# A change to a kernel

A Trainium2 kernel in Tile. Each change is traced through the code before it is run; then its result is given, and at the end why.

## The kernel

This version passes the check below.

~~~python
from contextlib import ExitStack
import concourse.bass as bass
import concourse.tile as tile
from concourse import mybir
from concourse.masks import make_identity
from concourse._compat import with_exitstack
FP = mybir.dt.float32
I32 = mybir.dt.int32
AF = mybir.ActivationFunctionType
ALU = mybir.AluOpType
AX = mybir.AxisListType
PSUM = bass.MemoryType.PSUM
DRAM = bass.MemoryType.DRAM
PE = mybir.EngineType.PE
DVE = mybir.EngineType.DVE
P = 128
LN_EPS = 1e-5
L2_EPS = 1e-12
@with_exitstack
def titans_moe_kernel(
    ctx: ExitStack,
    tc: tile.TileContext,
    x, Wq, Wk, Wv, conv_q, conv_k, conv_v, W_init, ln_gamma, ln_beta, Wg, Wo,
    Wr, br, W1, b1, g1, be1, W2, b2,
    out,
):
    nc = tc.nc
    B, L, D = x.shape
    N = B * L
    H = W_init.shape[1]
    DK = W_init.shape[2]
    E = Wr.shape[1]
    KS = conv_q.shape[1]
    HALO = KS - 1
    BLK = 512
    NB = N // BLK
    BPB = L // BLK
    NC = BLK // P
    NTT = N // P
    HH = H // 2
    NS = (2 * N + E * (P - 1)) // P
    xf = x.rearrange("b l d -> (b l) d")
    of = out.rearrange("b l d -> (b l) d")
    SPLIT = 12
    LANES = 3
    const = ctx.enter_context(tc.tile_pool(name="const", bufs=1))
    keep = ctx.enter_context(tc.tile_pool(name="keep", bufs=1))
    stp = ctx.enter_context(tc.tile_pool(name="stp", bufs=2))
    dram = ctx.enter_context(tc.tile_pool(name="dram", bufs=1, space=DRAM))
    pmm = ctx.enter_context(tc.tile_pool(name="pmm", bufs=6, space=PSUM))
    po = ctx.enter_context(tc.tile_pool(name="po", bufs=1, space=PSUM))
    pst = ctx.enter_context(tc.tile_pool(name="pst", bufs=1, space=PSUM))
    def bank():
        return pmm.tile([P, BLK], FP, name="mm")
    RW = D + 1
    xn_d = dram.tile([N, D], FP, name="xn_d")
    NQ = -(-NS // LANES)
    xs_d = dram.tile([P * NQ * LANES, RW], FP, name="xs_d")
    y_d = dram.tile([2 * N + LANES * P, D], FP, name="y_d")
    res_d = dram.tile([SPLIT * BLK, D], FP, name="res_d")
    XB = 2 * BLK
    LATE = (NB - SPLIT) * XB
    SCR = NB * XB
    WSZ = E * 2 * D
    BIG = max(LATE + 2 * WSZ + E * D, SCR + 10 * XB)
    big = keep.tile([P, BIG], FP, name="big")
    SCRN = BIG - SCR
    assert SPLIT % BPB == 0
    scr = big[:, SCR:]
    TAIL = SCRN - 4 * BLK
    osq, sqq = (
        scr[:, TAIL + z * 2 * BLK : TAIL + (z + 1) * 2 * BLK].rearrange(
            "p (o t) -> p o t", o=2
        )
        for z in range(2)
    )
    def at(off, n):
        return big[:, off : off + n]
    def block_at(i):
        return (i - SPLIT) * XB if i >= SPLIT else LATE + i * XB
    xnT = [at(block_at(i), XB).rearrange("p (a t) -> p a t", a=2) for i in range(NB)]
    w1 = at(LATE, WSZ).rearrange("p (e k) -> p e k", e=E)
    w2 = at(LATE + WSZ, WSZ).rearrange("p (e k) -> p e k", e=E)
    b1b = at(LATE + 2 * WSZ, E * D).rearrange("p (e k) -> p e k", e=E)
    def load_w(w, src, j, n, eng):
        es = slice(j * n, (j + 1) * n)
        eng.dma_start(
            out=w[:, es, :].rearrange("p e (a o) -> p e a o", a=2),
            in_=src[es].rearrange("e (a p) o -> p e a o", p=P),
        )
    def load_b1(j):
        es = bass.ts(j, E // 2)
        nc.sync.dma_start(
            out=b1b[:, es, :].rearrange("p e o -> p (e o)"),
            in_=b1[es].rearrange("e o -> (e o)").partition_broadcast(P),
        )
    ident = const.tile([P, P], FP, name="ident")
    make_identity(nc, ident)
    nhalf = const.tile([P, NC], FP, name="nhalf")
    nc.gpsimd.memset(nhalf, -0.5)
    row_i = const.tile([P, NTT, 2], I32, name="row_i")
    nc.gpsimd.iota(row_i, pattern=[[2 * P, NTT], [1, 2]], base=0, channel_multiplier=2)
    pos_i = const.tile([P, 2, NTT], I32, name="pos_i")
    wts = const.tile([P, 2, NTT], FP, name="wts")
    et_i = const.tile([1, NS], I32, name="et_i")
    g1T = const.tile([P, E, 4], FP, name="g1T")
    wr = const.tile([P, 2, E], FP, name="wr")
    brT = const.tile([E, 1], FP, name="brT")
    wT = {}
    def load_weight(n, w, eng):
        j = len(wT)
        wl = at(block_at(NB - 1 - j // 2) + j % 2 * 2 * D, 2 * D).rearrange(
            "p (o i) -> p o i", o=2
        )
        wT[n] = const.tile([P, 2, D], FP, name=f"w{n}T")
        eng.dma_start(out=wl, in_=w.rearrange("(o p) i -> p o i", p=P))
        return wl
    def turn_weight(n, wl):
        pw = bank()
        for a in range(2):
            for o in range(2):
                nc.tensor.transpose(
                    pw[:, a * D + o * P : a * D + (o + 1) * P],
                    wl[:, o, bass.ts(a, P)], ident,
                )
        nc.scalar.copy(wT[n].rearrange("p a o -> p (a o)"), pw)
    cw = {n: const.tile([P, 2, KS], FP, name=f"c{n}") for n in "kqv"}
    bd = const.tile([P, P], FP, name="bd")
    nc.gpsimd.memset(bd, 1.0)
    bd3 = bd.rearrange("p (h d) -> p h d", d=DK)
    nc.gpsimd.affine_select(
        out=bd3, in_=bd3, pattern=[[-DK, HH], [0, DK]], compare_op=ALU.is_ge,
        fill=0.0, base=0, channel_multiplier=1,
    )
    nc.gpsimd.affine_select(
        out=bd3, in_=bd3, pattern=[[DK, HH], [0, DK]], compare_op=ALU.is_ge,
        fill=0.0, base=DK - 1, channel_multiplier=-1,
    )
    cz = const.tile([P, P], FP, name="cz")
    nc.gpsimd.memset(cz, 1.0)
    nc.gpsimd.affine_select(
        out=cz, in_=cz, pattern=[[1, P]], compare_op=ALU.is_ge,
        fill=0.0, base=0, channel_multiplier=-1,
    )
    ex = const.tile([P, NC, 2, P], FP, name="ex")
    exf = ex.rearrange("p c o q -> p (c o q)")
    nc.gpsimd.memset(exf, 1.0)
    ex3 = exf.rearrange("p (c h d) -> p c h d", c=NC, d=DK)
    nc.gpsimd.affine_select(
        out=ex3, in_=ex3, pattern=[[-32, NC], [-1, H], [0, DK]],
        compare_op=ALU.is_equal, fill=0.0, base=0, channel_multiplier=1,
    )
    tiny = const.tile([P, 1], FP, name="tiny")
    nc.gpsimd.memset(tiny, LN_EPS * L2_EPS)
    tiny2 = const.tile([P, 1], FP, name="tiny2")
    nc.gpsimd.memset(tiny2, L2_EPS)
    s0c = const.tile([P, 2, DK], FP, name="s0c")
    s0 = const.tile([P, 2, P], FP, name="s0")
    gb = const.tile([P, 2], FP, name="gb")
    def load_small():
        for n, w in (("k", conv_k), ("v", conv_v), ("q", conv_q)):
            nc.scalar.dma_start(out=cw[n], in_=w.rearrange("(a p) j -> p a j", p=P))
        nc.scalar.dma_start(
            out=s0c, in_=W_init[0].rearrange("(o h) k v -> (h k) o v", o=2)
        )
        for j, w in enumerate((ln_gamma, ln_beta)):
            for h in range(HH):
                nc.sync.dma_start(
                    out=gb[bass.ts(h, DK), j : j + 1],
                    in_=w.rearrange("(d o) -> d o", o=1),
                )
    hm = const.tile([P, HH], FP, name="hm")
    par = const.tile([P, 2], FP, name="par")
    cen = const.tile([P, P], FP, name="cen")
    hv = const.tile([P, 2, 2, 32], FP, name="hv")
    nc.gpsimd.memset(hv, 0.0)
    NVZ = 2
    vzs = [const.tile([P, 2 * H * 32], FP, name=f"vz{r}") for r in range(NVZ)]
    for t in vzs:
        nc.gpsimd.memset(t, 0.0)
    halo = {n: const.tile([P, 2, HALO], FP, name=f"halo_{n}") for n in "kqv"}
    for t in halo.values():
        nc.gpsimd.memset(t, 0.0)
    czb = cz.unsqueeze(1).to_broadcast([P, 4, P])
    bdb = bd.unsqueeze(1).to_broadcast([P, 2, P])
    def more_constants():
        for n in "kqv":
            nc.vector.tensor_scalar(
                cw[n][:, :, KS - 1], cw[n][:, :, KS - 1], 1.0, None, ALU.add
            )
        nc.vector.tensor_copy(hm, bd3[:, :, 0])
        nc.vector.tensor_reduce(par, hm.rearrange("p (r j) -> p j r", j=2), AX.X, ALU.add)
        nc.vector.scalar_tensor_tensor(cen, bd, -1.0 / DK, ident, ALU.mult, ALU.add)
        for o in range(2):
            for z, f in enumerate((1.0 / DK, LN_EPS)):
                nc.vector.tensor_scalar(
                    hv[:, z, o, bass.ts(o, HH)], hm, f, None, ALU.mult
                )
        s0m = const.tile([P, 2], FP, name="s0m")
        nc.vector.tensor_reduce(s0m, s0c, AX.X, ALU.add)
        nc.vector.scalar_tensor_tensor(
            s0c, s0m.unsqueeze(2).to_broadcast([P, 2, DK]), -1.0 / DK, s0c,
            ALU.mult, ALU.add,
        )
        for o in range(2):
            nc.vector.tensor_tensor(
                s0[:, o, :].rearrange("p (h d) -> p h d", d=DK), bd3,
                s0c[:, o, :].unsqueeze(1).to_broadcast([P, HH, DK]), ALU.mult,
            )
    TE = NTT * E
    logit = scr[:, 0:TE].rearrange("p (t e) -> p t e", e=E)
    XT = NC * D
    assert TE + 4 * XT + 2 * BLK <= SCRN
    def ln_load(i):
        o_ = TE + (i % 2) * 2 * XT
        xt = scr[:, o_ : o_ + XT].rearrange("p (c d) -> p c d", c=NC)
        nc.sync.dma_start(
            out=xt, in_=xf[bass.ts(i, BLK), :].rearrange("(c p) d -> p c d", p=P)
        )
    def ln(i, sp):
        rows = bass.ts(i, BLK)
        o_ = TE + (i % 2) * 2 * XT
        xt = scr[:, o_ : o_ + XT].rearrange("p (c d) -> p c d", c=NC)
        xn = scr[:, o_ + XT : o_ + 2 * XT].rearrange("p (c d) -> p c d", c=NC)
        o_ = TE + 4 * XT + (i % 2) * BLK
        lgT = scr[0:E, o_ : o_ + BLK]
        st = sp.tile([P, NC, 6], FP, name="st")
        mv = sp.tile([P, NC, 2], FP, name="mv")
        for c in range(NC):
            nc.vector.bn_stats(st[:, c, :], xt[:, c, :])
            nc.vector.bn_aggr(mv[:, c, :], st[:, c, :])
        ve = sp.tile([P, NC], FP, name="ve")
        nc.vector.tensor_scalar(ve, mv[:, :, 1], LN_EPS, None, ALU.add)
        rs = sp.tile([P, NC], FP, name="rs")
        nc.gpsimd.tensor_tensor(rs, ve, nhalf, ALU.pow)
        mr = sp.tile([P, NC], FP, name="mr")
        nc.vector.scalar_tensor_tensor(mr, mv[:, :, 0], -1.0, rs, ALU.mult, ALU.mult)
        for c in range(NC):
            nc.scalar.activation(
                xn[:, c, :], xt[:, c, :], AF.Identity,
                bias=mr[:, c : c + 1], scale=rs[:, c : c + 1],
            )
        nc.scalar.dma_start(
            out=xn_d[rows, :].rearrange("(c p) d -> p c d", p=P), in_=xn
        )
        if i + 2 < NB:
            ln_load(i + 2)
        for a in range(2):
            pt = bank()
            for c in range(NC):
                nc.tensor.transpose(
                    pt[:, bass.ts(c, P)], xn[:, c, bass.ts(a, P)], ident
                )
            nc.scalar.copy(xnT[i][:, a, :], pt)
        pl = bank()
        for a in range(2):
            nc.tensor.matmul(
                pl[0:E, :], wr[:, a, :], xnT[i][:, a, :], start=(a == 0), stop=(a == 1)
            )
        nc.scalar.activation(lgT, pl[0:E, :], AF.Identity, bias=brT)
        pt = bank()
        for c in range(NC):
            nc.tensor.transpose(
                pt[:, bass.ts(c, E)], lgT[:, bass.ts(c, P)], ident[:E, :E]
            )
        nc.vector.tensor_copy(
            logit[:, bass.ts(i, NC), :],
            pt[:, 0 : NC * E].rearrange("p (c e) -> p c e", e=E),
        )
    def routing(qp):
        room = {"at": TE, "end": 7 * TE}
        def take(n):
            o_ = room["at"]
            room["at"] += n
            assert room["at"] <= room["end"]
            return scr[:, o_ : o_ + n]
        def big_():
            return take(TE).rearrange("p (t e) -> p t e", e=E)
        t, l2, sa, tot = big_(), big_(), big_(), big_()
        oh = [big_(), big_()]
        room["end"] = TAIL
        def small():
            return take(NTT)
        def over_e(t):
            return t.unsqueeze(2).to_broadcast([P, NTT, E])
        iom = take(E)
        nc.gpsimd.iota(
            iom, pattern=[[1, E]], base=-E, channel_multiplier=0,
            allow_small_or_imprecise_dtypes=True,
        )
        iomb = iom.unsqueeze(1).to_broadcast([P, NTT, E])
        ones = take(P)
        nc.gpsimd.memset(ones, 1.0)
        tri = take(P)
        nc.gpsimd.affine_select(
            out=tri, in_=ones, pattern=[[1, P]], compare_op=ALU.is_gt,
            fill=0.0, base=0, channel_multiplier=-1,
        )
        io64 = take(NTT)
        nc.gpsimd.iota(
            io64, pattern=[[P, NTT]], base=0, channel_multiplier=0,
            allow_small_or_imprecise_dtypes=True,
        )
        ios = take(NS)[0:1, :]
        nc.gpsimd.iota(
            ios, pattern=[[1, NS]], base=0, channel_multiplier=0,
            allow_small_or_imprecise_dtypes=True,
        )
        def first_max(src, k):
            m = small()
            nc.vector.tensor_reduce(m, src, AX.X, ALU.max)
            yield
            nc.vector.tensor_tensor(t, src, over_e(m), ALU.is_equal)
            yield
            nc.vector.tensor_tensor(t, t, iomb, ALU.mult)
            yield
            ix = small()
            nc.vector.tensor_reduce(ix, t, AX.X, ALU.min)
            yield
            nc.vector.tensor_tensor(oh[k], iomb, over_e(ix), ALU.is_equal)
            yield
            return m
        m1 = yield from first_max(logit, 0)
        nc.vector.scalar_tensor_tensor(l2, oh[0], -3.0e38, logit, ALU.mult, ALU.add)
        yield
        m2 = yield from first_max(l2, 1)
        msk = l2
        nc.vector.tensor_tensor(msk, oh[0], oh[1], ALU.add)
        hb = NTT // 2
        for j in range(2):
            pt = bank()
            nc.tensor.matmul(
                pt, ones, msk[:, bass.ts(j, hb), :], start=True, stop=True
            )
            nc.scalar.copy(
                tot[:, bass.ts(j, hb), :], pt.rearrange("p (t e) -> p t e", e=E)
            )
        yield
        def scan(src, n, mk):
            cur, s, r = src, 1, 0
            while s < n:
                nxt = mk(r)
                nc.vector.tensor_copy(nxt[:, 0:s], cur[:, 0:s])
                nc.vector.tensor_tensor(
                    nxt[:, s:n], cur[:, s:n], cur[:, 0 : n - s], ALU.add
                )
                yield
                cur, s, r = nxt, 2 * s, r + 1
            return cur
        inc = yield from scan(tot, NTT, lambda r: (sa, t)[r % 2])
        cnt = take(E)
        nc.vector.tensor_copy(cnt, inc[:, NTT - 1, :])
        pos = sa
        nc.vector.tensor_tensor(pos, inc, tot, ALU.subtract)
        yield
        for j in range(2):
            pt = bank()
            nc.tensor.matmul(pt, tri, msk[:, bass.ts(j, hb), :], start=True, stop=True)
            nc.vector.tensor_tensor(
                pos[:, bass.ts(j, hb), :], pos[:, bass.ts(j, hb), :],
                pt.rearrange("p (t e) -> p t e", e=E), ALU.add,
            )
        yield
        cmpt = tot.rearrange("p t e -> p (t e)").rearrange("p (e t) -> p e t", e=E)
        nc.vector.tensor_tensor(
            cmpt, cnt.unsqueeze(2).to_broadcast([P, E, NTT]),
            io64.unsqueeze(1).to_broadcast([P, E, NTT]), ALU.is_gt,
        )
        yield
        nt = take(E)
        nc.vector.tensor_reduce(nt, cmpt, AX.X, ALU.add)
        yield
        tend = yield from scan(nt, E, lambda r: take(E))
        base = take(E)
        nc.vector.tensor_tensor(base, tend, nt, ALU.subtract)
        nc.vector.tensor_scalar(base, base, float(P), None, ALU.mult)
        nc.vector.tensor_tensor(
            pos, pos, base.unsqueeze(1).to_broadcast([P, NTT, E]), ALU.add
        )
        yield
        posf = take(2 * NTT).rearrange("p (k t) -> p k t", k=2)
        for k in range(2):
            nc.vector.tensor_tensor(t, pos, oh[k], ALU.mult)
            yield
            nc.vector.tensor_reduce(posf[:, k, :], t, AX.X, ALU.add)
            yield
        nc.vector.tensor_copy(pos_i, posf)
        yield
        room["at"], room["end"] = 2 * TE, 5 * TE
        nc.vector.tensor_tensor(t, logit, over_e(m1), ALU.subtract)
        nc.scalar.activation(t, t, AF.Exp)
        e2 = small()
        nc.vector.tensor_tensor(e2, m2, m1, ALU.subtract)
        nc.scalar.activation(e2, e2, AF.Exp)
        yield
        sm = small()
        nc.vector.tensor_reduce(sm, t, AX.X, ALU.add)
        yield
        p1 = small()
        nc.vector.reciprocal(p1, sm)
        p2 = small()
        nc.vector.tensor_tensor(p2, e2, p1, ALU.mult)
        den = small()
        nc.vector.tensor_tensor(den, p1, p2, ALU.add)
        nc.vector.tensor_scalar(den, den, 1e-9, None, ALU.max)
        rden = small()
        nc.vector.reciprocal(rden, den)
        nc.vector.tensor_tensor(wts[:, 0, :], p1, rden, ALU.mult)
        nc.vector.tensor_tensor(wts[:, 1, :], p2, rden, ALU.mult)
        yield
        le = take(NS * E)[0:1, :].rearrange("p (s e) -> p s e", e=E)
        nc.vector.tensor_tensor(
            le, ios.unsqueeze(2).to_broadcast([1, NS, E]),
            tend[0:1, :].unsqueeze(1).to_broadcast([1, NS, E]), ALU.is_ge,
        )
        yield
        et = take(NS)[0:1, :]
        nc.vector.tensor_reduce(et, le, AX.X, ALU.add)
        nc.vector.tensor_scalar(et_i, et, float(E - 1), None, ALU.min)
        yield
    def name(ins):
        return ins.ins if isinstance(ins, bass.BassInstruction) else ins
    def wait_for(ins, others):
        for o in others:
            tc.add_manual_dep(
                name(ins), o.name,
                mybir.DependencyInfo(
                    mybir.DependencyClass.Sync, mybir.DependencyReason.DATA
                ),
                reason="rows of several scatters",
            )
    def scatter_rows(done, dst, index, src):
        ins = nc.gpsimd.indirect_dma_start(
            out=dst[:, :],
            out_offset=bass.IndirectOffsetOnAxis(ap=index, axis=0),
            in_=src,
            in_offset=None,
        )
        tc.keep_in_program_order(ins)
        ins = name(ins)
        for j, o in enumerate(reversed(done)):
            if j != LANES - 1:
                tc.declare_no_dep(ins, o, reason="no two write the same row")
        if len(done) >= LANES:
            wait_for(ins, done[-LANES:][:1])
        done.append(ins)
    xs_done, y_done = [], []
    NXT = 7
    xt2 = [
        at(LATE + 3 * WSZ // 2 + j * 2 * RW, 2 * RW).rearrange("p (k w) -> p k w", k=2)
        for j in range(NXT)
    ]
    assert NXT * 2 * RW <= WSZ // 2 and LANES * RW <= XB
    empty = at(LATE, LANES * RW).rearrange("p (q w) -> p q w", q=LANES)
    def load_rows(g):
        t = xt2[g % NXT]
        nc.sync.dma_start(
            out=t[:, :, 0:D],
            in_=xn_d[bass.ts(g, P), :].unsqueeze(1).to_broadcast([P, 2, D]),
        )
    def scatter():
        for g in range(NXT):
            load_rows(g)
        for g in range(NTT):
            t = xt2[g % NXT]
            nc.gpsimd.tensor_copy(
                t[:, :, D : D + 1].bitcast(I32), row_i[:, g, :].unsqueeze(2)
            )
            for k in range(2):
                scatter_rows(xs_done, xs_d, pos_i[:, k, g : g + 1], t[:, k, :])
                if k == 1 and g + NXT < NTT:
                    load_rows(g + NXT)
                yield
    def empty_row():
        nc.gpsimd.memset(empty, 0.0)
        nc.gpsimd.iota(
            empty[:, :, D : D + 1].bitcast(I32), pattern=[[P, LANES], [1, 1]],
            base=2 * N, channel_multiplier=1,
        )
    A = {}
    G = {}
    state = {}
    todo = {"ln": 2, "route": None, "scatter": None}
    def tick():
        if todo["scatter"] is not None:
            if next(todo["scatter"], "end") == "end":
                todo["scatter"] = None
    def tick_behind(ins):
        if todo["scatter"] is not None:
            n = len(xs_done)
            tick()
            if len(xs_done) > n:
                wait_for(xs_done[-1], [name(ins)])
    def over_d(t, n):
        return t.unsqueeze(2).to_broadcast([P, n, DK])
    def values(t):
        return t.rearrange("p (a s d) -> p a s d", s=4, d=DK)[:, :, 0:4:3, :]
    def project(i, n, bp):
        a_ = A.setdefault(i, {})
        zT = bp.tile([P, 2, BLK], FP, name=f"{n}T", bufs=1 if n == "v" else 2)
        a_[n] = zT
        for o in range(2):
            pp = bank()
            for a in range(2):
                nc.tensor.matmul(
                    pp, wT[n][:, a, bass.ts(o, P)], xnT[i][:, a, :],
                    start=(a == 0), stop=(a == 1),
                )
            raw = bp.tile([P, HALO + BLK], FP, name="raw")
            nc.scalar.copy(raw[:, 0:HALO], halo[n][:, o, :])
            nc.scalar.copy(raw[:, HALO:], pp)
            if i % BPB < BPB - 1:
                nc.scalar.copy(halo[n][:, o, :], pp[:, BLK - HALO :])
            else:
                nc.gpsimd.memset(halo[n][:, o, :], 0.0)
            acc = bp.tile([P, BLK], FP, name="acc")
            nc.scalar.activation(
                acc, pp, AF.Copy, scale=cw[n][:, o, KS - 1 : KS]
            )
            for j in range(KS - 1):
                nc.vector.scalar_tensor_tensor(
                    acc, raw[:, j : j + BLK], cw[n][:, o, j : j + 1], acc,
                    ALU.mult, ALU.add,
                )
            nc.scalar.activation(zT[:, o, :], acc, AF.Silu)
            tick()
    def keys(i, bp):
        a_ = A[i]
        kt = bp.tile([P, NC, D], FP, name="kt")
        ss = bp.tile([P, NC, H], FP, name="ss", bufs=1)
        for u in range(2):
            pt = bank()
            for c in range(2):
                for o in range(2):
                    nc.tensor.transpose(
                        pt[:, c * D + o * P : c * D + (o + 1) * P],
                        a_["k"][:, o, bass.ts(2 * u + c, P)], ident,
                    )
            nc.scalar.copy(kt[:, 2 * u : 2 * u + 2, :].rearrange("p c d -> p (c d)"), pt)
            sq = bp.tile([P, BLK], FP, name="sqk", bufs=1)
            nc.scalar.activation(sq, pt, AF.Square)
            nc.vector.tensor_reduce(
                ss[:, 2 * u : 2 * u + 2, :].rearrange("p c h -> p (c h)"),
                sq.rearrange("p (h d) -> p h d", d=DK), AX.X, ALU.add,
            )
        a_["kt"], a_["ss"] = kt, ss
    def keys_root(i, bp):
        ss = A[i]["ss"]
        nc.scalar.activation(ss, ss, AF.Sqrt, bias=tiny2)
    def keys_rest(i, bp):
        rn = bp.tile([P, NC, H], FP, name="rn")
        nc.vector.reciprocal(rn, A[i]["ss"])
        A[i]["rn"] = rn
    def vals(i, u):
        a_ = A[i]
        a_.setdefault("vz", [])
        pt = bank()
        for c in range(2):
            for o in range(2):
                nc.tensor.matmul(
                    pt[:, c * D + o * P : c * D + (o + 1) * P],
                    a_["v"][:, o, bass.ts(2 * u + c, P)], cen,
                    start=True, stop=True,
                )
        vz = vzs[(2 * i + u) % NVZ]
        rn = a_["rn"][:, 2 * u : 2 * u + 2, :].rearrange("p c h -> p (c h)")
        nc.vector.tensor_tensor(
            values(vz),
            pt.rearrange("p (a s d) -> p a s d", s=2, d=DK),
            over_d(rn, 2 * H).rearrange("p (a s) d -> p a s d", s=2),
            ALU.mult,
        )
        for c in range(2):
            a_["vz"].append(vz[:, c * H * 32 : (c + 1) * H * 32])
    def mask_q(g, cp):
        i, c = divmod(g, NC)
        qm = cp.tile([P, 2, 2, P], FP, name="qm")
        nc.gpsimd.tensor_tensor(
            qm, A[i]["q"][:, :, bass.ts(c, P)].unsqueeze(2).to_broadcast([P, 2, 2, P]),
            par.unsqueeze(1).unsqueeze(3).to_broadcast([P, 2, 2, P]), ALU.mult,
        )
        A[i].setdefault("qm", {})[c] = qm
        if c % 2 == 0:
            tick()
    def scores(g, cp):
        i, c = divmod(g, NC)
        a_, cols = A[i], bass.ts(c, P)
        qm = a_["qm"].pop(c)
        ps = [bank() for r in range(4)]
        for o in range(2):
            for r in range(4):
                rows = bass.ts(r, 32)
                nc.tensor.matmul(
                    ps[r][:, bass.ts(o, 2 * P)], a_["k"][rows, o, cols], qm[rows, o, :, :],
                    start=True, stop=True,
                )
        sm = []
        for r in range(4):
            s = cp.tile([P, 2, 2, P], FP, name="sm", bufs=8)
            ins = nc.vector.tensor_tensor(
                s.rearrange("p o j q -> p (o j) q"),
                ps[r].rearrange("p (z q) -> p z q", q=P), czb, ALU.mult,
            )
            sm.append(s)
            if r % 2 == 0:
                tick_behind(ins)
        G[g] = sm
    def mix(g, bp, cp):
        i, c = divmod(g, NC)
        a_, cols, sm = A[i], bass.ts(c, P), G.pop(g)
        in_seq = g % (BPB * NC)
        vz = a_["vz"][c]
        if in_seq == 0:
            state["p"] = pst.tile([P, 2, P], FP, name="st")
            state["s"] = s0
        pu = state["p"]
        if c % 2 == 0:
            a_["pso"] = po.tile([P, 2, 2, P], FP, name="pso")
        pso = a_["pso"]
        for o in range(2):
            nc.tensor.matmul(
                pso[:, o, c % 2, :], state["s"][:, o, :], a_["q"][:, o, cols],
                start=(c % 2 == 0 and o == 0), stop=False, skip_group_check=True,
            )
        for o in range(2):
            for j in range(2):
                for r in range(4):
                    h = o * HH + 2 * r + j
                    nc.tensor.matmul(
                        pso[bass.ts(r, 32), o, c % 2, :], vz[:, bass.ts(h, 32)],
                        sm[r][:, o, j, :],
                        start=False, stop=(j == 1), skip_group_check=True,
                    )
        if in_seq == 0:
            for o in range(2):
                nc.tensor.matmul(
                    pu[:, o, :], ident, s0[:, o, :],
                    start=(o == 0), stop=False, skip_group_check=True,
                )
        if in_seq < BPB * NC - 1:
            for o in range(2):
                nc.tensor.matmul(
                    pu[:, o, :], a_["kt"][:, c, bass.ts(o, P)],
                    values(vz)[:, bass.ts(o, 4)],
                    start=False, stop=True, skip_group_check=True,
                )
            s2 = stp.tile([P, 2, P], FP, name="s")
            ins = nc.vector.tensor_tensor(s2, pu, bdb, ALU.mult)
            state["s"] = s2
            tick_behind(ins)
        if c == 0:
            a_["oc"] = bp.tile([P, 2, BLK], FP, name="oc", bufs=2)
        if c % 2 == 1:
            to = slice((c - 1) * P, (c + 1) * P)
            src = pso.rearrange("p o c q -> p o (c q)")
            nc.scalar.copy(a_["oc"][:, :, to], src)
            nc.scalar.activation(osq[:, :, to], src, AF.Square)
    def q_squares(i):
        for o in range(2):
            nc.scalar.activation(sqq[:, o, :], A[i]["q"][:, o, :], AF.Square)
    def sums(i, cs):
        pv = bank()
        for z, t in enumerate((osq, sqq)):
            for o in range(2):
                for c in cs:
                    nc.tensor.matmul(
                        pv[bass.ts(c, 32), 0:P], hv[:, z, o, :], t[:, o, bass.ts(c, P)],
                        start=(z == 0 and o == 0), stop=(z == 1 and o == 1),
                        skip_group_check=True,
                    )
        A[i]["pv"] = pv
    def sums_root(i, cs, bp):
        a_ = A[i]
        rows = slice(cs[0] * 32, (cs[-1] + 1) * 32)
        if "sd" not in a_:
            a_["sd"] = bp.tile([P, P], FP, name="sd", bufs=1)
        nc.scalar.activation(
            a_["sd"][rows, :], a_["pv"][rows, 0:P], AF.Sqrt, bias=tiny[rows, :]
        )
    def norm_root(i, cs):
        rows = slice(cs[0] * 32, (cs[-1] + 1) * 32)
        rs = A[i]["sd"]
        nc.vector.reciprocal(rs[rows, :], rs[rows, :])
    def norm_out(i, cs):
        a_ = A[i]
        rows = slice(cs[0] * 32, (cs[-1] + 1) * 32)
        to = slice(cs[0] * P, (cs[-1] + 1) * P)
        n = len(cs) * P
        rs = a_["sd"]
        oc = a_["oc"]
        for o in range(2):
            pb = bank()
            for z, c in enumerate(cs):
                nc.tensor.matmul(
                    pb[:, bass.ts(z, P)], ex[rows, c, o, :], rs[rows, :],
                    start=True, stop=True,
                )
            nc.vector.scalar_tensor_tensor(
                oc[:, o, to], oc[:, o, to], gb[:, 0:1], pb[:, 0:n], ALU.mult, ALU.mult
            )
        for o in range(2):
            pg = bank()
            for a in range(2):
                nc.tensor.matmul(
                    pg[:, 0:n], wT["g"][:, a, bass.ts(o, P)], xnT[i][:, a, to],
                    start=(a == 0), stop=(a == 1),
                )
            nc.vector.scalar_tensor_tensor(
                oc[:, o, to], oc[:, o, to], gb[:, 1:2], pg[:, 0:n], ALU.add, ALU.mult
            )
    def rows2(t, u):
        return t[bass.ts(u, 2 * P), :].rearrange("(c p) d -> p c d", p=P)
    def y_at(u):
        j = u % 3 if u < SPLIT * NC // 2 else 3 + u % 3
        return at(SCR + j * 4 * D, 4 * D).rearrange("p (z d) -> p z d", z=4)
    def r_at(u):
        return at(SCR + 24 * D + u % 3 * 2 * D, 2 * D).rearrange("p (c d) -> p c d", c=2)
    assert 30 * D <= TAIL
    def gather(u):
        ins = nc.sync.dma_start(
            out=y_at(u).rearrange("p (c k) d -> p c k d", k=2),
            in_=y_d[u * 4 * P : (u + 1) * 4 * P, :].rearrange(
                "(c p k) d -> p c k d", p=P, k=2
            ),
        )
        wait_for(ins, y_done[-LANES:])
    def experts_out(u, r, behind):
        y = y_at(u)
        for z in range(4):
            c, k = divmod(z, 2)
            w = wts[:, k, 2 * u + c : 2 * u + c + 1]
            if behind:
                nc.scalar.activation(y[:, z, :], y[:, z, :], AF.Copy, scale=w)
            else:
                nc.vector.scalar_tensor_tensor(
                    r[:, c, :], y[:, z, :], w, r[:, c, :], ALU.mult, ALU.add
                )
        if behind:
            yk = y.rearrange("p (c k) d -> p c k d", k=2)
            for k in range(2):
                nc.gpsimd.tensor_tensor(r, r, yk[:, :, k, :], ALU.add)
        nc.sync.dma_start(out=rows2(of, u), in_=r)
    def ahead(u, cp):
        xr = cp.tile([P, 2, D], FP, name="xr")
        nc.sync.dma_start(out=xr, in_=rows2(xf, u))
        if 2 * u >= SPLIT * NC:
            gather(u)
        A[2 * u // NC].setdefault("xr", {})[u] = xr
    def project_out(u):
        i, c = divmod(2 * u, NC)
        a_ = A[i]
        xr = a_["xr"].pop(u)
        py = bank()
        for c_ in range(2):
            for o in range(2):
                nc.tensor.matmul(
                    py[:, bass.ts(c_, D)], a_["oc"][:, o, bass.ts(c + c_, P)],
                    wT["o"][:, o, :], start=(o == 0), stop=(o == 1),
                )
        nc.vector.tensor_tensor(xr, py.rearrange("p (c d) -> p c d", c=2), xr, ALU.add)
        if i < SPLIT:
            nc.sync.dma_start(out=rows2(res_d, u), in_=xr)
        else:
            experts_out(u, xr, False)
        if c == NC - 2:
            del A[i]
    def finish_early():
        n = SPLIT * NC // 2
        for u in range(n + 2):
            if u < n:
                gather(u)
                nc.sync.dma_start(out=r_at(u), in_=rows2(res_d, u))
            if u >= 2:
                experts_out(u - 2, r_at(u - 2), True)
            yield
    def attention(first, last, bp, cp, beside):
        every = list(range(NC))
        project(first, "k", bp)
        beside(-4)
        keys(first, bp)
        keys_root(first, bp)
        keys_rest(first, bp)
        project(first, "v", bp)
        beside(-3)
        project(first, "q", bp)
        vals(first, 0)
        beside(-2)
        mask_q(first * NC, cp)
        project(first + 1, "k", bp)
        beside(-1)
        for st in range((last - first) * NC):
            g = first * NC + st
            i, c = divmod(g, NC)
            prev, more, more2 = i > first, i + 1 < last, i + 2 < last
            if c < NC - 1:
                mask_q(g + 1, cp)
            scores(g, cp)
            if st >= 1:
                mix(g - 1, bp, cp)
            if c == 0:
                vals(i, 1)
                if more:
                    project(i + 1, "v", bp)
            elif c == 1:
                if more:
                    keys(i + 1, bp)
                if prev:
                    sums(i - 1, every)
                if more:
                    project(i + 1, "q", bp)
                    keys_root(i + 1, bp)
                if prev:
                    sums_root(i - 1, every, bp)
                    norm_root(i - 1, every)
                if more:
                    keys_rest(i + 1, bp)
            elif c == 2:
                if more:
                    vals(i + 1, 0)
                if prev:
                    for j in range(NC // 2):
                        ahead((i - 1) * NC // 2 + j, cp)
                    norm_out(i - 1, every)
            else:
                if more:
                    mask_q(g + 1, cp)
                if more2:
                    project(i + 2, "k", bp)
                if prev:
                    for j in range(NC // 2):
                        project_out((i - 1) * NC // 2 + j)
                q_squares(i)
            beside(st)
        i = last - 1
        for cs in (every[:2], every[2:]):
            u = (i * NC + cs[0]) // 2
            ahead(u, cp)
            if cs[0] > 0:
                mix(last * NC - 1, bp, cp)
            sums(i, cs)
            sums_root(i, cs, bp)
            norm_root(i, cs)
            norm_out(i, cs)
            project_out(u)
        beside((last - first) * NC)
    with ExitStack() as ph:
        bp = ph.enter_context(tc.tile_pool(name="bp", bufs=2))
        cp = ph.enter_context(tc.tile_pool(name="cp", bufs=2))
        sp = ph.enter_context(tc.tile_pool(name="sp", bufs=2))
        qp = ph.enter_context(tc.tile_pool(name="qp", bufs=1))
        ln_load(0)
        nc.scalar.dma_start(out=wr, in_=Wr.rearrange("(a p) e -> p a e", p=P))
        nc.scalar.dma_start(out=brT, in_=br.rearrange("(e o) -> e o", o=1))
        wk = load_weight("k", Wk, nc.scalar)
        ln_load(1)
        wv = load_weight("v", Wv, nc.scalar)
        load_small()
        wq, wg, wo = (
            load_weight(n, w, nc.sync) for n, w in (("q", Wq), ("g", Wg), ("o", Wo))
        )
        ln(0, sp)
        turn_weight("k", wk)
        more_constants()
        ln(1, sp)
        turn_weight("v", wv)
        for n, w in (("q", wq), ("g", wg), ("o", wo)):
            turn_weight(n, w)
        def beside(st):
            if st == 4 * NC - 1:
                load_w(w1, W1, 0, E // 4, nc.sync)
            for j in range(1, 4):
                if st == (2 * j + 2) * NC + 2:
                    load_w(w1, W1, j, E // 4, nc.sync)
            if st == 10 * NC + 2:
                load_w(w2, W2, 0, E // 4, nc.sync)
            if todo["ln"] < NB:
                for _ in range(2):
                    ln(todo["ln"], sp)
                    todo["ln"] += 1
                return
            if todo["route"] is None:
                todo["route"] = routing(qp)
            if st == NC + 2:
                empty_row()
            elif NC + 2 < st <= NC + 10:
                t0, t1 = (j * NQ // 8 for j in (st - NC - 3, st - NC - 2))
                for q in range(LANES):
                    nc.scalar.dma_start(
                        out=xs_d.rearrange("(t q p) w -> p q t w", q=LANES, p=P)[
                            :, q, t0:t1, :
                        ],
                        in_=empty[:, q, :].unsqueeze(1).to_broadcast([P, t1 - t0, RW]),
                    )
            if todo["route"] != "done":
                for _ in range(4):
                    if next(todo["route"], "end") == "end":
                        todo["route"] = "done"
                        load_b1(0)
                        load_b1(1)
                        break
            elif st >= NC + 10 and not xs_done and todo["scatter"] is None:
                todo["scatter"] = scatter()
        attention(0, SPLIT, bp, cp, beside)
        while todo["scatter"] is not None:
            tick()
    with ExitStack() as ph:
        wp = ph.enter_context(tc.tile_pool(name="wp", bufs=1, reuse_waits="tile"))
        mp = ph.enter_context(tc.tile_pool(name="mp", bufs=3, reuse_waits="tile"))
        b2b = wp.tile([P, E, D], FP, name="b2b")
        nc.scalar.dma_start(
            out=b2b.rearrange("p e o -> p (e o)"),
            in_=b2.rearrange("e o -> (e o)").partition_broadcast(P),
        )
        for j in range(1, 4):
            load_w(w2, W2, j, E // 4, nc.scalar)
        gl = wp.tile([E, 2, D], FP, name="gl")
        nc.sync.dma_start(out=gl[:, 0, :], in_=g1)
        nc.sync.dma_start(out=gl[:, 1, :], in_=be1)
        pg = bank()
        for j in range(2):
            for a in range(2):
                nc.tensor.transpose(
                    pg[:, bass.ts(2 * j + a, E)], gl[:, j, bass.ts(a, P)], ident[:E, :E]
                )
        nc.vector.tensor_copy(
            g1T.rearrange("p e j -> p j e"),
            pg[:, 0 : 4 * E].rearrange("p (j e) -> p j e", e=E),
        )
        M = {}
        def fetch(t):
            xg = mp.tile([P, RW], FP, name="xg", bufs=10)
            ins = nc.sync.dma_start(out=xg, in_=xs_d[bass.ts(t, P), :])
            wait_for(ins, xs_done[-LANES:])
            M[t] = {"xg": xg}
        def spare(t):
            pool, name = ((po, "pso"), (pst, "st"))[t % 2]
            return pool.tile([P, D], FP, name=f"pt{t % 2}", tag=name)
        def turn(t):
            d_ = M[t]
            pt = spare(t)
            for a in range(2):
                nc.tensor.transpose(pt[:, bass.ts(a, P)], d_["xg"][:, bass.ts(a, P)], ident)
            xT = mp.tile([P, 2, P], FP, name="xTs")
            nc.scalar.copy(xT.rearrange("p a t -> p (a t)"), pt[:, 0:D])
            d_["xT"] = xT
        def up(t):
            d_ = M[t]
            d_["e_pe"], d_["e_v"] = (
                nc.values_load(
                    et_i[0:1, t : t + 1], engines=(eng,), min_val=0, max_val=E - 1,
                    skip_runtime_bounds_check_because="clamped to the experts",
                )
                for eng in (PE, DVE)
            )
            e_v = d_["e_v"]
            pu = bank()
            for a in range(2):
                nc.tensor.matmul(
                    pu[:, 0:D], d_["xT"][:, a, :],
                    w1[:, bass.ds(d_["e_pe"], 1), bass.ts(a, D)].rearrange(
                        "p e o -> p (e o)"
                    ),
                    start=(a == 0), stop=(a == 1),
                )
            hs = mp.tile([P, D], FP, name="hs")
            nc.vector.tensor_tensor(
                hs, pu[:, 0:D],
                b1b[:, bass.ds(e_v, 1), :].rearrange("p e o -> p (e o)"), ALU.add,
            )
            st = mp.tile([P, 6], FP, name="hst")
            nc.vector.bn_stats(st, hs)
            mv = mp.tile([P, 2], FP, name="hmv")
            nc.vector.bn_aggr(mv, st)
            ve = mp.tile([P, 1], FP, name="hve")
            nc.vector.tensor_scalar(ve, mv[:, 1:2], LN_EPS, None, ALU.add)
            rs = mp.tile([P, 1], FP, name="hrs")
            nc.gpsimd.tensor_tensor(rs, ve, nhalf[:, 0:1], ALU.pow)
            gt = mp.tile([P, 4], FP, name="gt", bufs=6)
            nc.vector.tensor_copy(
                gt, g1T[:, bass.ds(e_v, 1), :].rearrange("p e j -> p (e j)")
            )
            d_.update(hs=hs, mv=mv, rs=rs, gt=gt)
        def norm(t):
            d_ = M[t]
            hn = mp.tile([P, D], FP, name="hn")
            nc.vector.tensor_scalar(
                hn, d_["hs"], d_["mv"][:, 0:1], d_["rs"], ALU.subtract, ALU.mult
            )
            d_["hn"] = hn
        def bend(t):
            d_ = M[t]
            pt = bank()
            for a in range(2):
                nc.tensor.transpose(pt[:, bass.ts(a, P)], d_["hn"][:, bass.ts(a, P)], ident)
            hT = mp.tile([P, 2, P], FP, name="hTs")
            for a in range(2):
                nc.scalar.activation(
                    hT[:, a, :], pt[:, bass.ts(a, P)], AF.Gelu,
                    bias=d_["gt"][:, 2 + a : 3 + a], scale=d_["gt"][:, a : a + 1],
                )
            d_["hT"] = hT
        def down(t):
            d_ = M.pop(t)
            pd = bank()
            for a in range(2):
                nc.tensor.matmul(
                    pd[:, 0:D], d_["hT"][:, a, :],
                    w2[:, bass.ds(d_["e_pe"], 1), bass.ts(a, D)].rearrange(
                        "p e o -> p (e o)"
                    ),
                    start=(a == 0), stop=(a == 1),
                )
            ys = mp.tile([P, D], FP, name="ys", bufs=5)
            nc.vector.tensor_tensor(
                ys, pd[:, 0:D],
                b2b[:, bass.ds(d_["e_v"], 1), :].rearrange("p e o -> p (e o)"), ALU.add,
            )
            scatter_rows(y_done, y_d, d_["xg"][:, D : D + 1].bitcast(I32), ys)
        with tc.manual_schedule(engines={PE, DVE, mybir.EngineType.Activation}):
            for t in range(-4, NS + 3):
                for part, lag in (
                    (fetch, -4), (turn, -1), (up, 0), (norm, 1), (bend, 2), (down, 3),
                ):
                    if 0 <= t - lag < NS:
                        part(t - lag)
    with ExitStack() as ph:
        bp = ph.enter_context(tc.tile_pool(name="bp2", bufs=2, reuse_waits="tile"))
        cp = ph.enter_context(tc.tile_pool(name="cp2", bufs=2, reuse_waits="tile"))
        early = finish_early()
        def beside2(st):
            for _ in range(1 if st % 2 else 2):
                next(early, None)
        attention(SPLIT, NB, bp, cp, beside2)
        for _ in early:
            pass
_INS = [
    "L0_attn_hidden_states", "L0_attn_Wq", "L0_attn_Wk", "L0_attn_Wv",
    "L0_attn_conv_q", "L0_attn_conv_k", "L0_attn_conv_v", "L0_attn_W_init",
    "L0_attn_ln_gamma", "L0_attn_ln_beta", "L0_attn_Wg", "L0_attn_Wo",
    "L0_ffn_Wr", "L0_ffn_br", "L0_ffn_W1", "L0_ffn_b1", "L0_ffn_g1",
    "L0_ffn_be1", "L0_ffn_W2", "L0_ffn_b2",
]
_OUTS = [((4, 2048, 256), "float32")]
def kernel(**inputs):
    import numpy as _np
    import concourse.bacc as _bacc
    import concourse.tile as _tile
    from concourse import mybir as _mybir
    from concourse.bass_utils import run_bass_kernel_spmd as _run
    nc = _bacc.Bacc("TRN2", target_bir_lowering=False, num_devices=1)
    arrays, args = {}, []
    for name in _INS:
        a = _np.ascontiguousarray(inputs[name])
        arrays[f"in_{name}_dram"] = a
        args.append(nc.dram_tensor(f"in_{name}_dram", a.shape, _mybir.dt.from_np(a.dtype), kind="ExternalInput").ap())
    for i, (shape, dtype) in enumerate(_OUTS):
        dt = _mybir.dt.from_np(_np.dtype(dtype))
        args.append(nc.dram_tensor(f"out_{i}_dram", shape, dt, kind="ExternalOutput").ap())
    with _tile.TileContext(nc) as tc:
        titans_moe_kernel(tc, *args)
    r = _run(nc, [arrays], core_ids=[0])
    got = tuple(r.results[0][f"out_{i}_dram"] for i in range(len(_OUTS)))
    return got[0]
~~~

## The check

Each version is built for the chip and then run in the instruction-level simulator with its race detector on. The run must end, and the outputs must be finite and agree with the reference within bounds. A version can fail by a data race, a semaphore race, a deadlock, NaN or inf, wrong values, a read of memory that it has not written, or a refusal by the build. The simulator fills memory that was never written with NaN and refuses most reads of bytes that still belong to an earlier tile. Tile gives a tile its slot at its first write; tiles of one tag take their slots in the order in which the code first writes them, while other ready work may be reordered; a deadlock over slots is found when the kernel is built. The race detector takes semaphore waits and drains, with what follows from them, as order. Queue order serves between TensorE's matmuls and transposes, except in the row-tile case below; on another engine it does not order a compute instruction's write after an earlier compute instruction's read, whatever the distance. It also counts as data races, when nothing orders them, two engines on one PSUM bank and 32-partition quadrant, reads included; two matmuls from different row tiles of one tiling mode into one bank and quadrant; and two Pool instructions in which different Q7 cores both read or both write the same 16 partitions, the cores being counted from each operand's start partition. A wait on an engine's compute instruction covers its earlier compute instructions. Most reads of SBUF or PSUM bytes last written under another tensor's name are refused, padding included.

## Change 1, to the kernel above

~~~diff
--- before.py
+++ after.py
@@ -873,13 +873,6 @@
                     load_w(w1, W1, j, E // 4, nc.sync)
             if st == 10 * NC + 2:
                 load_w(w2, W2, 0, E // 4, nc.sync)
-            if todo["ln"] < NB:
-                for _ in range(2):
-                    ln(todo["ln"], sp)
-                    todo["ln"] += 1
-                return
-            if todo["route"] is None:
-                todo["route"] = routing(qp)
             if st == NC + 2:
                 empty_row()
             elif NC + 2 < st <= NC + 10:
@@ -891,8 +884,14 @@
                         ],
                         in_=empty[:, q, :].unsqueeze(1).to_broadcast([P, t1 - t0, RW]),
                     )
+            if todo["ln"] < NB:
+                ln(todo["ln"], sp)
+                todo["ln"] += 1
+                return
+            if todo["route"] is None:
+                todo["route"] = routing(qp)
             if todo["route"] != "done":
-                for _ in range(4):
+                for _ in range(5):
                     if next(todo["route"], "end") == "end":
                         todo["route"] = "done"
                         load_b1(0)
~~~

### Trace

1. The diff, all inside `beside(st)`.
- Hunk 1 removes the leading block (two `ln` calls per step, `return`, creation of `routing`).
- Hunk 2 reinserts it below the `empty_row()` / `xs_d` fill branch, with one `ln` per step. It touches `xnT[i]`, the `xt`/`xn`/`lgT` areas of `scr`, `logit`, `xn_d`, `empty`, pool `sp` and the `mm` banks.
- Hunk 2 also raises routing steps per call from 4 to 5, which moves the `scr` work, `load_b1` and the start of `scatter`.

2. Numbers. N = 8192, NB = 16, NC = 4, NTT = 64, D = 256, XB = 1024, LATE = 4096, SCR = 16384. `hb*E = 512` with hb = 32 gives E = 16, so WSZ = 8192, TE = 1024, BIG = 26624, SCRN = 10240, TAIL = 8192. Blocks 0..11 lie at 4096 + 1024·i; blocks 12..15 at 0..4095.

3. New `ln` timetable. `todo["ln"]` starts at 2. `beside(-4)` runs ln(2), `beside(-1)` ln(5), and `beside(st)` ln(st+6), ending with ln(15) at st = 9. Before the change ln(15) came at st = 2.

4. Is every `xnT[i]` written before its first read? `project(i+2,"k")` is traced at st = 4i+3, and ln(i+2) at st = i−4. Block 2 is read at st = 3 and written at −4; block 11 is read at st = 39 and written at 5. Every write comes first. The `ln_load(i + 2)` chain inside `ln` keeps its parity. The staged weights in blocks 15, 14, 13 are read by `turn_weight` before `attention`.

5. `empty_row()` at st = 6 and the fills at st = 7..14 now sit above the `return`, so they fire at the same steps as before. `empty = at(LATE, 771)` overlays `xnT[0]`, whose last read is `norm_out(0)` at st = 6, traced before `beside(6)`. The next writer is `load_w(w1, W1, 0, ...)` at st = 15, after the last fill at 14.

6. Does `ln` scratch collide with `osq`/`sqq`? `ln` ends at TE + 4·XT + 2·BLK = 1024 + 4096 + 1024 = 6144, below TAIL = 8192. Routing is first advanced at st = 10, after ln(15) has written `logit`, so its `take` areas from TE upward follow all `ln` accesses in trace order on the tensor `big`.

7. Routing length, counted in yields: first_max 5, +1, first_max 5, +1 (12); scan of 64: 6 (18); +1, +1, +1, +1 (22); scan of 16: 4 (26); +1 (27); posf 4 (31); pos_i 1 (32); then 1, 1, 1, 1, 1 (37). The 38th `next` ends it. At 5 per call, st = 10..16 gives 35 and st = 17 finishes. Before: st = 3..12 at 4 per call.

8. `load_b1` moves from st = 12 to 17. `b1b` starts at 4096 + 16384 = 20480 = SCR + 4096, covering `scr[4096:8192]`. This holds `tot`, `oh` and the small takes from 7168. `load_b1` is traced after the last routing instruction, and `ln` has finished by st = 9, so neither writes over `b1b` later.

9. `scatter` is created at st = 18 instead of 14. `xt2` starts at 4096 + 12288 = 16384 and spans 7·514 = 3598, that is `scr[0:3598]`: `logit`, `t`, and the room reused from 2·TE. All routing reads are traced earlier, at st ≤ 17. It does not reach `b1b` at `scr[4096]`. The fills of `xs_d` (st ≤ 14) precede the first scatter.

10. Does the later start leave the scatter unfinished? It needs 128 yields. Per block the ticks are 6 from `project`, 2 from `mask_q`, 8 from `scores` and up to 4 from `mix`, about 20. Steps 19..47 offer about 140, fewer near the end where `more` is false. Any remainder is drained by `while todo["scatter"] is not None: tick()`, which runs before the expert phase loads `w2` chunks 2 and 3 over `xt2`. Chunk 0 of `w2` at st = 42 covers 12288..14336, which is blocks 8 and 9, outside `xt2`.

11. PSUM `mm` slots (6). ln takes 4 banks, each written and read within the call. `scores` holds 4, all read inside it; `pv` is read inside step c == 1, before `beside`. No `mm` tile stays live across a `beside` call, so the later `ln` calls at st = 3..9 cannot wait on a reader traced after them. The routing banks are likewise consumed before their `yield`.

12. New neighbours. `tick_behind(ins)` binds scatter DMAs to different DVE instructions, always one traced just before, so the edge points backward and forms no cycle. On Pool, ln's `pow` at st = 6 now follows `empty_row`'s memset and iota; all operands start at partition 0, so each Q7 core keeps its own 16 partitions. The Trainium skill (GPSIMD Engine Reference) warns only of a different core reading those partitions. ln adds table switches on ScalarE, which cost time only.

13. Weighing. No read precedes its write, no overlay is written before its last reader, and slot use is unchanged per call. The riskiest moved access is `load_rows` into `xt2` over routing's scratch; it is closed by `elif st >= NC + 10 and not xs_done`, reachable only once `todo["route"] == "done"`. The forecast is a pass.

Verdict before the run: it passes the check (chance of passing: 88 in 100).

### Result

The version passed the check. It also gave the right result on a Trainium2 chip.

## Why change 1 passed

A near version produced NaN or inf:

~~~text
NonfiniteError: xs_d_76 has 7967 nan elements, 24.21875%
~~~

From that version to this one:

~~~diff
--- before.py
+++ after.py
@@ -874,10 +874,4 @@
             if st == 10 * NC + 2:
                 load_w(w2, W2, 0, E // 4, nc.sync)
-            if todo["ln"] < NB:
-                ln(todo["ln"], sp)
-                todo["ln"] += 1
-                return
-            if todo["route"] is None:
-                todo["route"] = routing(qp)
             if st == NC + 2:
                 empty_row()
@@ -891,4 +885,10 @@
                         in_=empty[:, q, :].unsqueeze(1).to_broadcast([P, t1 - t0, RW]),
                     )
+            if todo["ln"] < NB:
+                ln(todo["ln"], sp)
+                todo["ln"] += 1
+                return
+            if todo["route"] is None:
+                todo["route"] = routing(qp)
             if todo["route"] != "done":
                 for _ in range(5):
~~~

The risk lies in the `return` that ends the `ln` branch of `beside`. With one `ln` per call, `todo["ln"]` runs from 2 at `beside(-4)` to ln(15) at st = 9, so that `return` is taken through st = 9. `empty_row()` fires only at `st == NC + 2` (6) and the eight fills of `xs_d` only at st = 7..14, once each. The rule comes from the code: a branch keyed to one value of `st` is lost if a `return` above it fires at that step. In the original, two `ln` calls per step finished at st = 2, before the window opened.

This version places the branch above `if todo["ln"] < NB:`, so all nine steps run. The near version leaves it below: `empty_row()` and the fills at st = 7, 8, 9 are skipped. The rows of `t` in 0..3·NQ//8 then get no fill, and `scatter_rows` writes only routed rows.

The message names `xs_d_76`, 7967 elements at 24.21875%. That is a read of 128 × 257 = 32896 elements with 31 × 257 = 7967 NaN: 31 whole unwritten rows of one tile, the shape that `fetch`, the only reader of `xs_d`, loads. On a chip those rows' last column would serve as the scatter index into `y_d` (not run).

The trace in hindsight. The forecast was right. Steps 3 and 5 decided it: ln(15) at st = 9, and the fill branch "above the `return`". Step 5 noted the placement without following out what the opposite order loses.

Step 10 holds: `scores` calls `tick_behind` at r = 0 and 2, eight times per block, and the total of about 20 is right. One sentence of step 12 is false: `ln` adds no table switches on ScalarE. It uses only `AF.Identity` and copies, and the Trainium skill (ScalarE: Activation LUTs) states that these are in every table set. This does not touch the verdict.

Step 2 inferred E = 16 from `hb*E = 512`, since the shapes are not printed. The result settles step 10's doubt about finishing the 128 scatter yields and step 9's overlay of `xt2` on routing scratch.

To carry over. When a change stretches a phase that leaves a per-step callback by an early `return`, list every `st ==` or `st` range branch below that `return` and check that none falls in the steps now cut short.
